# A change to a kernel

A Trainium2 kernel in raw Bass. Each change is traced through the code before it is run; then its result is given, and at the end why.

## The inputs

The reference program's inputs, by name, type and shape:

~~~text
x: float32 [32, 512, 512]
ctx_1024: float32 [32, 77, 512]
L0_xattn_Wq: float32 [512, 1024]
L0_xattn_bq: float32 [1024]
L0_xattn_Wk: float32 [512, 1024]
L0_xattn_bk: float32 [1024]
L0_xattn_Wv: float32 [512, 1024]
L0_xattn_bv: float32 [1024]
L0_xattn_Wo: float32 [1024, 512]
L0_xattn_bo: float32 [512]
L0_xattn_ln_gamma: float32 [512]
L0_xattn_ln_beta: float32 [512]
~~~

## The kernel

This version passes the check below. Parts that the changes do not touch are left out, as marked.

~~~python
from contextlib import ExitStack
import concourse.bass as bass
from concourse import mybir
F32 = mybir.dt.float32
F32R = mybir.dt.float32r
ALU = mybir.AluOpType
ACT = mybir.ActivationFunctionType
AX_X = mybir.AxisListType.X
P = 128
EPS = 1e-5
def three_passes(nc, out, stationary, moving, first, last):
    (s_hi, s_lo), (m_hi, m_lo) = stationary, moving
# ... lines 13 to 17 left out
def build_kernel(nc, x, ctx_in, wq, bq, wk, bk, wv, bv, wo, bo, gamma, beta, out):
    B, S, D = x.shape
    KEYS = ctx_in.shape[1]
    H = wq.shape[1]
    DH = 64
    PAIRS = H // P
    DC = D // P
    QT = S // P
# ... lines 26 to 30 left out
    RT = GROUP // P
    HALF = H // 2
    W2 = 2 * KEYS
    K_SCALE = float(DH) ** -0.5
    assert K_SCALE == 0.125 and D == 512 and S == 512 and H == 1024
# ... lines 36 to 38 left out
    with ExitStack() as whole:
        def sem(name):
            return whole.enter_context(nc.semaphore(name))
        def sb(stack, name, shape, dt=F32):
            return stack.enter_context(nc.sbuf_tensor(name, shape, dt))
        banks = [whole.enter_context(nc.psum_tensor(f"bank{i}", [P, 512], F32)) for i in range(8)]
        wq_s = sb(whole, "wq_s", [P, 2, DC, H], F32R)
        wo_s = sb(whole, "wo_s", [P, 2, PAIRS, D], F32R)
        ident = sb(whole, "ident", [P, P])
        gam = sb(whole, "gam", [P, DC])
        bet = sb(whole, "bet", [P, DC])
# ... lines 50 to 57 stand in the diff
    HALF = g["HALF"]
    wq_s, wo_s, ident, gam, bet, bq_c, minus_half, eps_c = (
        g["wq_s"], g["wo_s"], g["ident"], g["gam"], g["bet"], g["bq_c"], g["minus_half"], g["eps_c"])
    wq, wk, wv, wo, bq, bk, bv = g["wq"], g["wk"], g["wv"], g["wo"], g["bq"], g["bk"], g["bv"]
    k_dram, v_dram, ctx_rows = g["k_dram"], g["v_dram"], g["ctx_rows"]
    with ExitStack() as st:
        wk_s = sb(st, "wk_s", [P, 2, DC, H], F32R)
        wv_s = sb(st, "wv_s", [P, 2, DC, H], F32R)
        w_raw = sb(st, "w_raw", [P, 2, H])
        c_n = sb(st, "c_n", [P, RT, D])
        c_T = sb(st, "c_T", [P, 2, DC, P])
        c_s = sb(st, "c_s", [P, 2, DC, GROUP], F32R)
# ... lines 70 to 74 left out
        stats = sb(st, "c_stats", [P, RT, 6])
        mv = sb(st, "c_mv", [P, RT, 2])
        counts = sb(st, "c_counts", [P, 1])
        var_eps = sb(st, "c_var_eps", [P, RT])
        rstd = sb(st, "c_rstd", [P, RT])
        ps_k = [banks[0], banks[1]]
        ps_v = [[banks[2], banks[3]], [banks[4], banks[5]]]
        ps_t = [banks[6], banks[7]]
# ... lines 83 to 106 left out
        chunks = [(w.rearrange("(c p) n -> c p n", p=P)[c], [ws[:, i, c, :] for i in range(2)])
                  for w, ws in ((wk, wk_s), (wv, wv_s), (wq, wq_s)) for c in range(DC)]
        chunks += [(wo.rearrange("(c a p) n -> c p a n", p=P, a=2)[c],
                    [wo_s[:, i, 2 * c:2 * c + 2, :] for i in range(2)]) for c in range(PAIRS // 2)]
        EARLY = 2 * DC
        block = st.enter_context(nc.Block())
        @block.sync
        def _(sp):
            def load_context(row, t):
                sp.dma_start(c_n[:, t, :], ctx_rows[bass.ds(row, P), :]).then_inc(ctx_loaded[t], 16)
            def load_weight(n):
                if n >= 2:
                    sp.wait_ge(w_split, n - 1)
                dst = w_raw[:, n % 2, :]
                if n >= 3 * DC:
                    dst = dst.rearrange("p (a n) -> p a n", a=2)
                sp.dma_start(dst, chunks[n][0]).then_inc(w_loaded[n % 2], 16)
# ... lines 124 to 135 stand in the diff
                if not last:
                    next_rows = [offset(sp, r * STEP + STEP + t * P) for t in range(RT)]
                    for t in range(RT):
                        sp.wait_ge(c_transposed, RT * r + t + 1)
                        load_context(next_rows[t], t)
                if first:
                    for n in range(EARLY, len(chunks)):
                        load_weight(n)
# ... lines 144 to 149 stand in the diff
        @block.gpsimd
        def _(pool):
            pool.memset(ident[:, :], 0.0).then_inc(consts_made, 1)
            pool.memset(minus_half[:, :], -0.5).then_inc(consts_made, 1)
            pool.memset(eps_c[:, :], EPS).then_inc(consts_made, 1)
            pool.wait_ge(consts_made, 3)
            pool.affine_select(out=ident[:, :], in_=ident[:, :], compare_op=ALU.not_equal, fill=1.0, base=0,
                               pattern=[[-1, P]], channel_multiplier=1).then_inc(consts_made, 1)
            def rstd_of(r):
                pool.wait_ge(c_aggregated, RT * (r + 1))
                pool.tensor_tensor(var_eps[:, :], mv[:, :, 1], eps_c[:, 0:RT], ALU.add).then_inc(c_var_eps, 1)
                pool.wait_ge(c_var_eps, r + 1)
                pool.tensor_tensor(rstd[:, :], var_eps[:, :], minus_half[:, 0:RT], ALU.pow).then_inc(c_rstd_done, 1)
# ... lines 163 to 168 stand in the diff
                for t in range(RT):
                    dve.wait_ge(ctx_loaded[t], 16 * (r + 1))
                    nc.vector.bn_stats(stats[:, t, :], c_n[:, t, :]).then_inc(c_stats_done, 1)
                dve.wait_ge(c_stats_done, RT * (r + 1))
                nc.vector.tensor_copy(counts[:, :], stats[:, RT - 1, 0:1]).then_inc(c_counted, 1)
                for t in range(RT):
                    nc.vector.bn_aggr(mv[:, t, :], stats[:, t, :]).then_inc(c_aggregated, 1)
            def normalise(r):
                for t in range(RT):
                    dve.wait_ge(c_rstd_done, r + 1)
                    nc.vector.tensor_scalar(c_n[:, t, :], c_n[:, t, :], mv[:, t, 0:1], rstd[:, t:t + 1],
                                            ALU.subtract, ALU.mult).then_inc(c_normed, 1)
            def split_weight(n):
                raw = w_raw[:, n % 2, :]
                if n >= 3 * DC:
                    raw = raw.rearrange("p (a n) -> p a n", a=2)
                hi, lo = chunks[n][1]
# ... lines 186 to 188 left out
                nc.vector.tensor_tensor(lo, raw, hi.bitcast(F32), ALU.subtract).then_inc(w_split, 1)
            def split_context(r, t):
                cols = slice(t * P, (t + 1) * P)
                dve.wait_ge(cT_ready, (RT * r + t + 1) * DC)
                nc.vector.tensor_copy(c_s[:, 0, :, cols], c_T[:, t % 2]).then_inc(c_rounded, 1)
                dve.wait_ge(c_rounded, RT * r + t + 1)
                nc.vector.tensor_tensor(c_s[:, 1, :, cols], c_T[:, t % 2], c_s[:, 0, :, cols].bitcast(F32),
                                        ALU.subtract).then_inc(c_split, 1)
# ... lines 197 to 204 stand in the diff
                split_weight(2 + t)
            for n in range(2 + RT, EARLY):
# ... lines 207 to 218 stand in the diff
                        if t >= 2:
                            dve.wait_ge(v_stored[t % 2], 16 * ((RT // 2) * r + 1))
                        elif not first:
                            dve.wait_ge(v_stored[t % 2], 16 * (RT // 2) * r)
                        nc.vector.tensor_tensor(v_st[:, t % 2, n * HALF:(n + 1) * HALF], ps_v[t % 2][n][:, :],
# ... lines 224 to 229 stand in the diff
            group(GROUPS - 1, False, True)
        @block.scalar
        def _(act):
            def evacuate_transposed(r, t):
                act.wait_ge(c_transposed, RT * r + t + 1)
                for c in range(DC):
                    if c == 0:
                        if t >= 2:
                            act.wait_ge(c_split, RT * r + t - 1)
                        elif type(r) is not int or r > 0:
                            act.wait_ge(c_split, RT * r + t - 1)
                    nc.scalar.activation(c_T[:, t % 2, c, :], ps_t[t % 2][:, c * P:(c + 1) * P], ACT.Identity,
                                         bias=bet[:, c:c + 1], scale=gam[:, c:c + 1]).then_inc(cT_ready, 1)
# ... lines 243 to 246 left out
            def group(r, first, last):
                rows = [offset(act, r * STEP + t * P) for t in range(RT)]
                for m in range(PAIRS):
# ... lines 250 to 254 left out
                    nc.scalar.activation(k_st[:, m % 2, :], ps_k[m % 2][:, :], ACT.Identity,
                                         bias=bk_8[:, m:m + 1], scale=K_SCALE).then_inc(k_ready, 1)
# ... lines 257 to 270 left out
        def _(pe):
            def transpose_tile(r, t, start):
# ... lines 273 to 275 left out
                for c in range(DC):
                    last = nc.tensor.transpose(ps_t[t % 2][:, c * P:(c + 1) * P], c_n[:, t, c * P:(c + 1) * P],
# ... lines 278 to 282 left out
            def group(r, first, last):
                pe.wait_ge(c_split, RT * (r + 1))
                for m in range(PAIRS):
# ... lines 286 to 288 left out
                    for c in range(DC):
                        if first and m == 0:
                            pe.wait_ge(w_split, c + 1)
                        mm = three_passes(nc, ps_k[m % 2][:, :], (wk_s[:, 0, c, cols], wk_s[:, 1, c, cols]),
                                          (c_s[:, 0, c, :], c_s[:, 1, c, :]), c == 0, c == DC - 1)
                    mm.then_inc(k_projected, 1)
                for t in range(RT):
                    rows = slice(t * P, (t + 1) * P)
                    for n in range(2):
# ... lines 298 to 300 left out
                        for c in range(DC):
                            if first and t == 0 and n == 0:
                                pe.wait_ge(w_split, DC + c + 1)
                            mm = three_passes(nc, ps_v[t % 2][n][:, :], (c_s[:, 0, c, rows], c_s[:, 1, c, rows]),
                                              (wv_s[:, 0, c, cols], wv_s[:, 1, c, cols]), c == 0, c == DC - 1)
# ... lines 306 to 311 stand in the diff
            group(GROUPS - 1, False, True)
def attend(nc, sem, sb, banks, g):
    B, S, D, KEYS, H = g["B"], g["S"], g["D"], g["KEYS"], g["H"]
    DH, PAIRS, DC, QT, W2 = g["DH"], g["PAIRS"], g["DC"], g["QT"], g["W2"]
# ... lines 316 to 329 stand in the diff
        k_s = sb(st, "k_s", [P, 2, PAIRS, W2], F32R)
        v_in = sb(st, "v_in", [KEYS, PAIRS, 2, DH])
        v_s = sb(st, "v_s", [KEYS, 2, PAIRS, PV], F32R)
        prob = sb(st, "prob", [P, 2, QT, 2, KEYS])
        pT_s = sb(st, "pT_s", [KEYS, 2, 2, 2, S], F32R)
        o_s = sb(st, "o_s", [P, 2, PAIRS, S], F32R)
        o_out = sb(st, "o_out", [P, 2, D])
        bo_b = sb(st, "bo_b", [P, D])
# ... lines 338 to 371 stand in the diff
        vb_split = sem("vb_split")
        q_projected = sem("q_projected")
        q_hi = sem("q_hi")
        q_lo = sem("q_lo")
# ... lines 376 to 383 left out
        o_ready = sem("o_ready")
        o_hi = sem("o_hi")
        o_lo = sem("o_lo")
# ... lines 387 to 393 stand in the diff
        def _(sp):
            def load_x(row, dst, loaded):
                sp.dma_start(dst[:, :, :], x_rows[bass.ds(row, S), :].rearrange("(t p) d -> p t d", p=P)).then_inc(loaded, 16)
            def load_k(key):
                sp.dma_start(k_in[:, :, :], k_dram[:, :, bass.ds(key, KEYS)].rearrange("m p c -> p m c")).then_inc(k_loaded, 16)
            def load_v(key):
                sp.dma_start(v_in[:, :, :, :], v_dram[bass.ds(key, KEYS), :].rearrange("k (m a d) -> k m a d", m=PAIRS, a=2)).then_inc(v_loaded, 16)
            def store_out(b, rows):
# ... lines 402 to 408 stand in the diff
            load_x(0, x_bo, x_reloaded)
            def batch(b, first, last):
                if not last:
                    next_row, next_key = offset(sp, b * S + S), offset(sp, b * KEYS + KEYS)
                if not first:
# ... lines 414 to 420 stand in the diff
                    sp.wait_ge(vb_split, b + 1)
                    load_v(next_key)
                if not first:
                    store_out(b - 1, out_row)
                    load_x(row, x_bo, x_reloaded)
            batch(0, True, False)
            with sp.Fori(1, B - 1) as b:
                batch(b, False, False)
            batch(B - 1, False, True)
            store_out(B - 1, [(B - 1) * S + t * P for t in range(QT)])
            for s in range(2):
                sp.wait_ge(out_stored[s], 16 * (QT // 2) * B)
        @block.gpsimd
        def _(pool):
# ... lines 435 to 445 stand in the diff
                    pool.tensor_tensor(x_bo[:, t, :], x_bo[:, t, :], bo_b[:, :], ALU.add).then_inc(residual_ready, 1)
            def values_low(b):
                pool.wait_ge(vb_rounded, b + 1)
                pool.tensor_tensor(v_halves[1], v_in[:, :, :, :], v_halves[0].bitcast(F32), ALU.subtract).then_inc(vb_split, 1)
            def divide(b, p):
                for h in range(2):
                    pr = prob[:, p % 2, 2 * h:2 * h + 2].rearrange("p t a k -> p (t a) k")
# ... lines 453 to 508 stand in the diff
                    dve.wait_ge(scores_ready, 2 * PAIRS * b)
                for a in range(2):
                    rows, cols = slice(a * DH, (a + 1) * DH), slice(a * KEYS, (a + 1) * KEYS)
                    nc.vector.tensor_copy(k_s[rows, 0, :, cols], k_in[rows]).then_inc(kb_rounded, 1)
                for a in range(2):
                    rows, cols = slice(a * DH, (a + 1) * DH), slice(a * KEYS, (a + 1) * KEYS)
                    dve.wait_ge(kb_rounded, 2 * b + a + 1)
                    nc.vector.tensor_tensor(k_s[rows, 1, :, cols], k_in[rows], k_s[rows, 0, :, cols].bitcast(F32),
                                            ALU.subtract).then_inc(kb_split, 1)
            def query_low(b, p):
                j = PAIRS * b + p
                dve.wait_ge(q_hi, j + 1)
                nc.vector.scalar_tensor_tensor(out=q_s[:, p % 2, 1, :], in0=ps_proj[Q_BANK[p]][:, :],
                                               scalar=bq_c[:, p:p + 1], in1=q_s[:, p % 2, 0, :].bitcast(F32),
                                               op0=ALU.add, op1=ALU.subtract).then_inc(q_lo, 1)
            def maxima(b, p):
                for h in range(2):
                    dve.wait_ge(scores_ready, 2 * (PAIRS * b + p) + h + 1)
                    nc.vector.tensor_reduce(neg_max[:, p % 2, 2 * h:2 * h + 2, :].rearrange("p t a -> p (t a)"),
                                            ps_s[h][:, 0:2 * W2].rearrange("p (t k) -> p t k", k=KEYS),
                                            AX_X, ALU.max, negate=True).then_inc(max_ready, 1)
            def reciprocals(b, p):
                for h in range(2):
                    dve.wait_ge(exp_ready, 2 * (PAIRS * b + p) + h + 1)
                    nc.vector.reciprocal(recip[:, p % 2, 2 * h:2 * h + 2, :], sums[:, p % 2, 2 * h:2 * h + 2, :]).then_inc(recip_ready, 1)
            def probs_low(b, p):
                for a in range(2):
                    dve.wait_ge(pT_hi, 2 * (PAIRS * b + p) + a + 1)
                    nc.vector.tensor_tensor(pT_s[:, p % 2, a, 1, :], ps_pT[a][0:KEYS, :],
                                            pT_s[:, p % 2, a, 0, :].bitcast(F32), ALU.subtract).then_inc(pT_lo, 1)
            def output_low(b, p):
# ... lines 540 to 615 stand in the diff
                if not (first and p < 2):
                    act.wait_ge(scores_ready, 2 * j - 2)
                nc.scalar.activation(q_s[:, p % 2, 0, :], ps_proj[Q_BANK[p]][:, :], ACT.Identity,
                                     bias=bq_c[:, p:p + 1]).then_inc(q_hi, 1)
            def exponentials(b, p, first):
                j = PAIRS * b + p
                if not (first and p < 2):
                    act.wait_ge(probs_transposed, 2 * j - 2)
                for h in range(2):
                    act.wait_ge(max_ready, 2 * j + h + 1)
                    for n in range(4):
                        t, a = 2 * h + n // 2, n % 2
                        last = nc.scalar.activation(prob[:, p % 2, t, a, :], ps_s[h][:, n * KEYS:(n + 1) * KEYS], ACT.Exp,
                                                    bias=neg_max[:, p % 2, t, a:a + 1],
                                                    accum_out=sums[:, p % 2, t, a:a + 1])
                    last.then_inc(exp_ready, 1)
            def probs_high(b, p, first):
                j = PAIRS * b + p
                for a in range(2):
                    act.wait_ge(probs_transposed, 2 * j + a + 1)
# ... lines 636 to 705 stand in the diff
            def score(b, p, n, first):
                j = PAIRS * b + p
                t, way = n // 3, n % 3
                h = t // 2
                if n == 0:
                    pe.wait_ge(q_lo, j + 1)
# ... lines 712 to 716 left out
                mm = nc.tensor.matmul(ps_s[h][:, (t % 2) * W2:(t % 2 + 1) * W2], q_s[:, p % 2, q_part, t * P:(t + 1) * P],
                                      k_s[:, k_part, p, :], start=way == 0, stop=way == 2)
                if n % 6 == 5:
                    mm.then_inc(scores_ready, 1)
            def transpose_prob(b, p, n, first):
# ... lines 722 to 727 left out
                mm = nc.tensor.transpose(ps_pT[a][0:KEYS, t * P:(t + 1) * P], prob[:, p % 2, t, a, :], ident[:, :])
                if t == QT - 1:
                    mm.then_inc(probs_transposed, 1)
            def scores(b, p, first):
                for n in range(3 * QT):
                    score(b, p, n, first)
            def transpose_probs(b, p, first):
                for n in range(2 * QT):
                    transpose_prob(b, p, n, first)
            def scores_and_transposes(b, p, b2, p2, first):
                ahead = QT
                for n in range(3 * QT):
                    score(b, p, n, first)
                    if n >= ahead:
                        transpose_prob(b2, p2, n - ahead, first)
            def weigh_values(b, p, first):
# ... lines 744 to 748 left out
                for a in range(2):
                    pe.wait_ge(pT_lo, 2 * j + a + 1)
                    cols = slice(a * DH, a * DH + P)
                    mm = three_passes(nc, ps_o[p % 2][:, :], (v_s[:, 0, p, cols], v_s[:, 1, p, cols]),
                                      (pT_s[:, p % 2, a, 0, :], pT_s[:, p % 2, a, 1, :]), a == 0, a == 1)
                mm.then_inc(o_ready, 1)
            def project_output(b, is_last):
                for t in range(QT):
                    if t == 0:
                        pe.wait_ge(o_lo, PAIRS * (b + 1))
                    if t < 2:
                        if not is_last:
                            pe.wait_ge(q_lo, PAIRS * (b + 1) + 2 + t)
                    else:
                        pe.wait_ge(out_ready, QT * b + t - 1)
                    rows = slice(t * P, (t + 1) * P)
                    for p in range(PAIRS):
# ... lines 766 to 803 stand in the diff
            project_output(B - 1, True)
def kernel(**inputs):
# ... lines 806 to 826 left out
~~~

## The check

Each version is built for the chip and then run in the instruction-level simulator with its race detector on. The run must end, and the outputs must be finite and agree with the reference within bounds. A version can fail by a data race, a semaphore race, a deadlock, NaN or inf, wrong values, a read of memory that it has not written, or a refusal by the build. The simulator fills memory that was never written with NaN and refuses most reads of bytes that still belong to an earlier tile.

## Change 1, to the kernel above

~~~diff
--- before.py
+++ after.py
@@ -50,8 +50,45 @@
         bq_c = sb(whole, "bq_c", [P, PAIRS])
         minus_half = sb(whole, "minus_half", [P, 4])
         eps_c = sb(whole, "eps_c", [P, 4])
+        x_in = sb(whole, "x_in", [P, QT, D])
+        x_n = sb(whole, "x_n", [P, QT, D])
+        x_stats = sb(whole, "x_stats", [P, QT, 6])
+        x_counts = sb(whole, "x_counts", [P, 1])
+        x_mv = sb(whole, "x_mv", [P, QT, 2])
+        x_var = sb(whole, "x_var", [P, QT])
+        x_rstd = sb(whole, "x_rstd", [P, QT])
+        x_loaded = sem("x_loaded")
+        x_stats_done = sem("x_stats_done")
+        x_counted = sem("x_counted")
+        x_aggregated = sem("x_aggregated")
+        x_var_eps = sem("x_var_eps")
+        x_rstd_done = sem("x_rstd_done")
+        x_normed = sem("x_normed")
+        x_transposed = sem("x_transposed")
+        xT_ready = sem("xT_ready")
         project_context(nc, sem, sb, banks, locals())
         attend(nc, sem, sb, banks, locals())
+def x_statistics(nc, dve, g, b):
+    for t in range(g["QT"]):
+        dve.wait_ge(g["x_loaded"], 16 * (b + 1))
+        nc.vector.bn_stats(g["x_stats"][:, t, :], g["x_in"][:, t, :]).then_inc(g["x_stats_done"], 1)
+def x_aggregate(nc, dve, g, b):
+    QT = g["QT"]
+    dve.wait_ge(g["x_stats_done"], QT * (b + 1))
+    nc.vector.tensor_copy(g["x_counts"][:, :], g["x_stats"][:, QT - 1, 0:1]).then_inc(g["x_counted"], 1)
+    for t in range(QT):
+        nc.vector.bn_aggr(g["x_mv"][:, t, :], g["x_stats"][:, t, :]).then_inc(g["x_aggregated"], 1)
+def x_inverse_deviation(nc, pool, g, b):
+    QT = g["QT"]
+    pool.wait_ge(g["x_aggregated"], QT * (b + 1))
+    pool.tensor_tensor(g["x_var"][:, :], g["x_mv"][:, :, 1], g["eps_c"][:, 0:QT], ALU.add).then_inc(g["x_var_eps"], 1)
+    pool.wait_ge(g["x_var_eps"], b + 1)
+    pool.tensor_tensor(g["x_rstd"][:, :], g["x_var"][:, :], g["minus_half"][:, 0:QT], ALU.pow).then_inc(g["x_rstd_done"], 1)
+def x_normalise(nc, dve, g, b):
+    for t in range(g["QT"]):
+        dve.wait_ge(g["x_rstd_done"], b + 1)
+        nc.vector.tensor_scalar(g["x_n"][:, t, :], g["x_in"][:, t, :], g["x_mv"][:, t, 0:1], g["x_rstd"][:, t:t + 1],
+                                ALU.subtract, ALU.mult).then_inc(g["x_normed"], 1)
 def project_context(nc, sem, sb, banks, g):
     B, D, H, PAIRS, DC, ROWS = g["B"], g["D"], g["H"], g["PAIRS"], g["DC"], g["ROWS"]
     GROUP, GROUPS, STEP, RT, K_SCALE = g["GROUP"], g["GROUPS"], g["STEP"], g["RT"], g["K_SCALE"]
@@ -124,12 +161,9 @@
             load_context(0, 0)
             for dst, src in ((gam, g["gamma"]), (bet, g["beta"]), (bq_c, bq), (bk_c, bk)):
                 sp.dma_start(dst[:, :], src).then_inc(consts_loaded, 16)
-            load_weight(0)
-            load_context(P, 1)
-            load_weight(1)
-            for t in range(2, RT):
+            for t in range(1, RT):
                 load_context(t * P, t)
-            for n in range(2, EARLY):
+            for n in range(EARLY):
                 load_weight(n)
             sp.dma_start(bv_b[:, :], bv.rearrange("(a n) -> a n", a=1).to_broadcast([P, H])).then_inc(bv_loaded, 16)
             def group(r, first, last):
@@ -144,6 +178,7 @@
             group(0, True, False)
             with sp.Fori(1, GROUPS - 1) as r:
                 group(r, False, False)
+            sp.dma_start(g["x_in"][:, :, :], g["x"].rearrange("b s d -> (b s) d")[0:g["S"], :].rearrange("(t p) d -> p t d", p=P)).then_inc(g["x_loaded"], 16)
             for s in range(2):
                 sp.wait_ge(k_stored[s], 16 * (PAIRS // 2) * GROUPS)
                 sp.wait_ge(v_stored[s], 16 * (RT // 2) * GROUPS)
@@ -163,6 +198,7 @@
             rstd_of(0)
             with pool.Fori(1, GROUPS) as r:
                 rstd_of(r)
+            x_inverse_deviation(nc, pool, g, 0)
         @block.vector
         def _(dve):
             def statistics(r):
@@ -197,8 +233,8 @@
             dve.wait_ge(consts_loaded, 64)
             nc.vector.tensor_scalar(bk_8[:, :], bk_c[:, :], K_SCALE, None, ALU.mult).then_inc(bk_scaled, 1)
             statistics(0)
+            normalise(0)
             split_weight(0)
-            normalise(0)
             split_weight(1)
             for t in range(RT):
                 split_context(0, t)
@@ -207,12 +243,16 @@
                 split_weight(n)
             dve.wait_ge(bv_loaded, 16)
             def group(r, first, last):
+                if not last:
+                    statistics(r + 1)
+                    normalise(r + 1)
+                else:
+                    x_statistics(nc, dve, g, 0)
+                    x_aggregate(nc, dve, g, 0)
+                    x_normalise(nc, dve, g, 0)
                 if first:
                     for m in range(PAIRS):
                         split_weight(EARLY + m)
-                if not last:
-                    statistics(r + 1)
-                    normalise(r + 1)
                 for t in range(RT):
                     for n in range(2):
                         dve.wait_ge(v_projected, 2 * RT * r + 2 * t + n + 1)
@@ -224,6 +264,11 @@
                                                 bv_b[:, n * HALF:(n + 1) * HALF], ALU.add).then_inc(v_ready, 1)
                     if not last:
                         split_context(r + 1, t)
+                if last:
+                    for c in range(DC):
+                        dve.wait_ge(g["x_transposed"], c + 1)
+                        nc.vector.tensor_scalar(g["x_in"][:, c, :], ps_t[c % 2][:, :], gam[:, c:c + 1], bet[:, c:c + 1],
+                                                ALU.mult, ALU.add).then_inc(g["xT_ready"], 1)
             group(0, True, False)
             with dve.Fori(1, GROUPS - 1) as r:
                 group(r, False, False)
@@ -306,6 +351,14 @@
                         mm.then_inc(v_projected, 1)
                     if not last:
                         transpose_tile(r + 1, t, False)
+                    else:
+                        pe.wait_ge(g["x_normed"], g["QT"])
+                        if t >= 2:
+                            pe.wait_ge(g["xT_ready"], t - 1)
+                        for q in range(g["QT"]):
+                            mm = nc.tensor.transpose(ps_t[t % 2][:, q * P:(q + 1) * P],
+                                                     g["x_n"][:, q, t * P:(t + 1) * P], ident[:, :])
+                        mm.then_inc(g["x_transposed"], 1)
             group(0, True, False)
             with pe.Fori(1, GROUPS - 1) as r:
                 group(r, False, False)
@@ -316,14 +369,13 @@
     wq_s, wo_s, ident, gam, bet, bq_c, minus_half, eps_c = (
         g["wq_s"], g["wo_s"], g["ident"], g["gam"], g["bet"], g["bq_c"], g["minus_half"], g["eps_c"])
     x, bo, out, k_dram, v_dram = g["x"], g["bo"], g["out"], g["k_dram"], g["v_dram"]
+    x_in, x_n = g["x_in"], g["x_n"]
+    x_loaded, x_normed, x_transposed, xT_ready = g["x_loaded"], g["x_normed"], g["x_transposed"], g["xT_ready"]
     x_rows = x.rearrange("b s d -> (b s) d")
     out_rows = out.rearrange("b s d -> (b s) d")
     PV = 3 * DH
     with ExitStack() as st:
-        x_in = sb(st, "x_in", [P, QT, D])
         x_bo = sb(st, "x_bo", [P, QT, D])
-        x_n = sb(st, "x_n", [P, QT, D])
-        x_T = sb(st, "x_T", [P, 2, S])
         x_s = sb(st, "x_s", [P, 2, DC, S], F32R)
         q_s = sb(st, "q_s", [P, 2, 2, S], F32R)
         k_in = sb(st, "k_in", [P, PAIRS, KEYS])
@@ -338,34 +390,20 @@
         neg_max = sb(st, "neg_max", [P, 2, QT, 2])
         sums = sb(st, "sums", [P, 2, QT, 2])
         recip = sb(st, "recip", [P, 2, QT, 2])
-        stats = sb(st, "x_stats", [P, QT, 6])
-        mv = sb(st, "x_mv", [P, QT, 2])
-        counts = sb(st, "x_counts", [P, 1])
-        var_eps = sb(st, "x_var_eps", [P, QT])
-        rstd = sb(st, "x_rstd", [P, QT])
         v_halves = [v_s[:, i].rearrange("k m (a d) -> k m a d", a=3)[:, :, 0:3:2, :] for i in range(2)]
         ps_proj = [banks[0], banks[1]]
         ps_s = [banks[2], banks[3]]
         ps_pT = [banks[4], banks[5]]
         ps_o = [banks[6], banks[7]]
         bo_loaded = sem("bo_loaded")
-        x_loaded = sem("x_loaded")
         x_reloaded = sem("x_reloaded")
         k_loaded = sem("k_loaded")
         v_loaded = sem("v_loaded")
         zeroed = sem("zeroed")
-        x_stats_done = sem("x_stats_done")
-        x_aggregated = sem("x_aggregated")
-        x_var_eps = sem("x_var_eps")
-        x_counted = sem("x_counted")
-        x_rstd_done = sem("x_rstd_done")
-        x_normed = sem("x_normed")
         residual_ready = sem("residual_ready")
-        x_transposed = sem("x_transposed")
-        xT_even = sem("xT_even")
-        xT_odd = sem("xT_odd")
         x_rounded = sem("x_rounded")
-        x_split = sem("x_split")
+        x_split_v = sem("x_split_v")
+        x_split_g = sem("x_split_g")
         kb_rounded = sem("kb_rounded")
         kb_split = sem("kb_split")
         vb_rounded = sem("vb_rounded")
@@ -387,7 +425,7 @@
         out_projected = sem("out_projected")
         out_ready = sem("out_ready")
         out_stored = [sem("out_stored0"), sem("out_stored1")]
-        Q_BANK = [0, 1, 0, 1, 0, 1, 0, 1]
+        Q_BANK = [0, 1, 0, 1, 1, 1, 1, 1]
         OUT_BANK = [1, 0, 1, 0]
         block = st.enter_context(nc.Block())
         @block.sync
@@ -402,7 +440,6 @@
                 for t in range(QT):
                     sp.wait_ge(out_ready, QT * b + t + 1)
                     sp.dma_start(out_rows[bass.ds(rows[t], P), :], o_out[:, t % 2, :]).then_inc(out_stored[t % 2], 16)
-            load_x(0, x_in, x_loaded)
             sp.dma_start(bo_b[:, :], bo.rearrange("(a n) -> a n", a=1).to_broadcast([P, D])).then_inc(bo_loaded, 16)
             load_k(0)
             load_v(0)
@@ -414,7 +451,8 @@
                     row = offset(sp, b * S)
                     out_row = [offset(sp, b * S + (t * P - S)) for t in range(QT)]
                 if not last:
-                    sp.wait_ge(x_normed, QT * (b + 1))
+                    sp.wait_ge(x_split_v, DC // 2 * (b + 1))
+                    sp.wait_ge(x_split_g, DC // 2 * (b + 1))
                     load_x(next_row, x_in, x_loaded)
                     sp.wait_ge(kb_split, 2 * b + 2)
                     load_k(next_key)
@@ -435,11 +473,11 @@
             pool.memset(k_s[:, :, :, :].bitcast(F32), 0.0).then_inc(zeroed, 1)
             pool.memset(v_s[:, :, :, :].bitcast(F32), 0.0).then_inc(zeroed, 1)
             pool.wait_ge(zeroed, 2)
-            def rstd_of(b):
-                pool.wait_ge(x_aggregated, QT * (b + 1))
-                pool.tensor_tensor(var_eps[:, :], mv[:, :, 1], eps_c[:, 0:QT], ALU.add).then_inc(x_var_eps, 1)
-                pool.wait_ge(x_var_eps, b + 1)
-                pool.tensor_tensor(rstd[:, :], var_eps[:, :], minus_half[:, 0:QT], ALU.pow).then_inc(x_rstd_done, 1)
+            def x_low(b):
+                for c in range(DC // 2, DC):
+                    pool.wait_ge(x_rounded, DC * b + c + 1)
+                    pool.tensor_tensor(x_s[:, 1, c, :], x_in[:, c, :], x_s[:, 0, c, :].bitcast(F32),
+                                       ALU.subtract).then_inc(x_split_g, 1)
             def residual(b, tiles):
                 for t in tiles:
                     pool.wait_ge(x_reloaded, 16 * (b + 1))
@@ -453,56 +491,53 @@
                     rc = recip[:, p % 2, 2 * h:2 * h + 2].rearrange("p t a -> p (t a)")
                     pool.wait_ge(recip_ready, 2 * (PAIRS * b + p) + h + 1)
                     pool.tensor_tensor(pr, pr, rc[:, :, None].to_broadcast([P, 4, KEYS]), ALU.mult).then_inc(probs_ready, 1)
-            rstd_of(0)
+            x_low(0)
             pool.wait_ge(bo_loaded, 16)
             def batch(b, first, last):
-                divide(b, 0)
-                values_low(b)
-                divide(b, 1)
-                if not last:
-                    rstd_of(b + 1)
-                for p in range(2, PAIRS):
-                    divide(b, p)
+                if not first:
+                    divide(b - 1, 7)
+                for p in range(1, PAIRS):
+                    if p == 7 and not last:
+                        x_low(b + 1)
+                    divide(b, p - 1)
+                    if p == 2:
+                        values_low(b)
+                        if not last:
+                            x_inverse_deviation(nc, pool, g, b + 1)
                     if 3 <= p < 3 + QT:
                         residual(b, [p - 3])
             batch(0, True, False)
             with pool.Fori(1, B - 1) as b:
                 batch(b, False, False)
             batch(B - 1, False, True)
+            divide(B - 1, 7)
         @block.vector
         def _(dve):
-            def statistics(b, tiles):
-                for t in tiles:
-                    dve.wait_ge(x_loaded, 16 * (b + 1))
-                    nc.vector.bn_stats(stats[:, t, :], x_in[:, t, :]).then_inc(x_stats_done, 1)
+            def statistics(b):
+                x_statistics(nc, dve, g, b)
             def aggregate(b):
-                dve.wait_ge(x_stats_done, QT * (b + 1))
-                nc.vector.tensor_copy(counts[:, :], stats[:, QT - 1, 0:1]).then_inc(x_counted, 1)
-                for t in range(QT):
-                    nc.vector.bn_aggr(mv[:, t, :], stats[:, t, :]).then_inc(x_aggregated, 1)
-            def normalise_x(b, tiles):
-                for t in tiles:
-                    dve.wait_ge(x_rstd_done, b + 1)
-                    nc.vector.tensor_scalar(x_n[:, t, :], x_in[:, t, :], mv[:, t, 0:1], rstd[:, t:t + 1],
-                                            ALU.subtract, ALU.mult).then_inc(x_normed, 1)
+                x_aggregate(nc, dve, g, b)
+            def normalise_x(b):
+                x_normalise(nc, dve, g, b)
             def values_high(b, first):
                 dve.wait_ge(v_loaded, 16 * (b + 1))
                 if not first:
                     dve.wait_ge(o_ready, PAIRS * b)
                 nc.vector.tensor_copy(v_halves[0], v_in[:, :, :, :]).then_inc(vb_rounded, 1)
-            def split_x(b, chunks):
-                for c in chunks:
-                    if c % 2:
-                        dve.wait_ge(x_transposed, DC * b + c + 1)
-                        nc.vector.tensor_scalar(x_T[:, 1, :], ps_proj[1][:, :], gam[:, c:c + 1], bet[:, c:c + 1],
-                                                ALU.mult, ALU.add).then_inc(xT_odd, 1)
-                        dve.wait_ge(xT_odd, DC // 2 * b + c // 2 + 1)
-                    else:
-                        dve.wait_ge(xT_even, DC // 2 * b + c // 2 + 1)
-                    nc.vector.tensor_copy(x_s[:, 0, c, :], x_T[:, c % 2, :]).then_inc(x_rounded, 1)
+            def shift_x(b, c):
+                dve.wait_ge(x_transposed, DC * b + c + 1)
+                nc.vector.tensor_scalar(x_in[:, c, :], ps_proj[0][:, :], gam[:, c:c + 1], bet[:, c:c + 1],
+                                        ALU.mult, ALU.add).then_inc(xT_ready, 1)
+            def round_x(b):
+                dve.wait_ge(q_projected, PAIRS * b)
+                for c in range(DC):
+                    dve.wait_ge(xT_ready, DC * b + c + 1)
+                    nc.vector.tensor_copy(x_s[:, 0, c, :], x_in[:, c, :]).then_inc(x_rounded, 1)
+            def x_low(b):
+                for c in range(DC // 2):
                     dve.wait_ge(x_rounded, DC * b + c + 1)
-                    nc.vector.tensor_tensor(x_s[:, 1, c, :], x_T[:, c % 2, :], x_s[:, 0, c, :].bitcast(F32),
-                                            ALU.subtract).then_inc(x_split, 1)
+                    nc.vector.tensor_tensor(x_s[:, 1, c, :], x_in[:, c, :], x_s[:, 0, c, :].bitcast(F32),
+                                            ALU.subtract).then_inc(x_split_v, 1)
             def split_keys(b, first):
                 dve.wait_ge(k_loaded, 16 * (b + 1))
                 if not first:
@@ -540,76 +575,67 @@
                 dve.wait_ge(o_hi, PAIRS * b + p + 1)
                 nc.vector.tensor_tensor(o_s[:, 1, p, :], ps_o[p % 2][:, :], o_s[:, 0, p, :].bitcast(F32),
                                         ALU.subtract).then_inc(o_lo, 1)
-            def add_residual(b, first):
-                for t in range(QT):
+            def add_residual(b, tiles):
+                for t in tiles:
                     dve.wait_ge(out_projected, QT * b + t + 1)
                     dve.wait_ge(residual_ready, QT * b + t + 1)
                     if t >= 2:
                         dve.wait_ge(out_stored[t % 2], 16 * ((QT // 2) * b + 1))
-                    elif not first:
+                    elif type(b) is not int or b > 0:
                         dve.wait_ge(out_stored[t % 2], 16 * (QT // 2) * b)
                     nc.vector.tensor_tensor(o_out[:, t % 2, :], ps_proj[OUT_BANK[t]][:, :], x_bo[:, t, :],
                                             ALU.add).then_inc(out_ready, 1)
-            statistics(0, range(QT))
-            aggregate(0)
-            normalise_x(0, range(QT))
-            split_x(0, range(DC))
+            for c in range(DC):
+                nc.vector.tensor_copy(x_s[:, 0, c, :], x_in[:, c, :]).then_inc(x_rounded, 1)
+            x_low(0)
             dve.wait_ge(zeroed, 2)
             def batch(b, first, last):
-                split_keys(b, first)
-                query_low(b, 0)
-                if not first:
-                    probs_low(b - 1, 6)
-                query_low(b, 1)
-                if not first:
-                    probs_low(b - 1, 7)
-                    output_low(b - 1, 6)
-                maxima(b, 0)
-                reciprocals(b, 0)
-                query_low(b, 2)
-                if not first:
-                    output_low(b - 1, 7)
-                values_high(b, first)
-                maxima(b, 1)
-                reciprocals(b, 1)
-                probs_low(b, 0)
-                if not last:
-                    statistics(b + 1, range(QT))
-                    aggregate(b + 1)
-                    normalise_x(b + 1, range(QT))
-                if not first:
-                    add_residual(b - 1, False)
-                for p in range(3, PAIRS):
+                for p in range(PAIRS):
+                    one, two, three = (None if first and p < lag else (b - (p < lag), (p - lag) % PAIRS) for lag in (1, 2, 3))
+                    if p == 7 and not last:
+                        round_x(b + 1)
                     query_low(b, p)
-                    maxima(b, p - 1)
-                    reciprocals(b, p - 1)
-                    probs_low(b, p - 2)
+                    if p == 2 and not first:
+                        output_low(*three)
+                    if one:
+                        maxima(*one)
                     if p == 7 and not last:
-                        split_x(b + 1, range(0, 2))
-                    output_low(b, p - 3)
-                maxima(b, 7)
-                if not last:
-                    split_x(b + 1, range(2, DC))
-                reciprocals(b, 7)
-                output_low(b, 5)
+                        x_low(b + 1)
+                    if p == 0:
+                        split_keys(b, first)
+                    if one:
+                        reciprocals(*one)
+                    if two:
+                        probs_low(*two)
+                    if p != 2 and three:
+                        output_low(*three)
+                    if 3 <= p < 3 + DC and not last:
+                        shift_x(b + 1, p - 3)
+                    if p == 2:
+                        values_high(b, first)
+                        if not last:
+                            statistics(b + 1)
+                            aggregate(b + 1)
+                        if not first:
+                            add_residual(b - 1, [0])
+                        if not last:
+                            normalise_x(b + 1)
+                        if not first:
+                            add_residual(b - 1, range(1, QT))
             batch(0, True, False)
             with dve.Fori(1, B - 1) as b:
                 batch(b, False, False)
             batch(B - 1, False, True)
+            maxima(B - 1, 7)
+            reciprocals(B - 1, 7)
             probs_low(B - 1, 6)
+            output_low(B - 1, 5)
             probs_low(B - 1, 7)
             output_low(B - 1, 6)
             output_low(B - 1, 7)
-            add_residual(B - 1, False)
+            add_residual(B - 1, range(QT))
         @block.scalar
         def _(act):
-            def scale_x(b, chunks, first):
-                for c in chunks:
-                    act.wait_ge(x_transposed, DC * b + c + 1)
-                    if not (first and c < 2):
-                        act.wait_ge(x_split, DC * b + c - 1)
-                    nc.scalar.activation(x_T[:, 0, :], ps_proj[0][:, :], ACT.Identity,
-                                         bias=bet[:, c:c + 1], scale=gam[:, c:c + 1]).then_inc(xT_even, 1)
             def query_high(b, p, first):
                 j = PAIRS * b + p
                 act.wait_ge(q_projected, j + 1)
@@ -636,70 +662,63 @@
                     if not (first and p < 2):
                         act.wait_ge(o_ready, j - 1)
                     nc.scalar.activation(pT_s[:, p % 2, a, 0, :], ps_pT[a][0:KEYS, :], ACT.Copy).then_inc(pT_hi, 1)
-            def output_high(b, p, first):
+            def output_high(b, p):
                 act.wait_ge(o_ready, PAIRS * b + p + 1)
-                if not first:
+                if type(b) is not int or b > 0:
                     act.wait_ge(out_projected, QT * b)
                 nc.scalar.activation(o_s[:, 0, p, :], ps_o[p % 2][:, :], ACT.Copy).then_inc(o_hi, 1)
-            scale_x(0, range(0, DC, 2), True)
             def batch(b, first, last):
-                query_high(b, 0, first)
-                if not first:
-                    probs_high(b - 1, 6, False)
-                query_high(b, 1, first)
-                if not first:
-                    probs_high(b - 1, 7, False)
-                    output_high(b - 1, 6, True)
-                exponentials(b, 0, first)
-                query_high(b, 2, first)
-                if not first:
-                    output_high(b - 1, 7, True)
-                exponentials(b, 1, first)
-                probs_high(b, 0, first)
-                for p in range(3, PAIRS):
+                for p in range(PAIRS):
+                    one, two, three = (None if first and p < lag else (b - (p < lag), (p - lag) % PAIRS) for lag in (1, 2, 3))
                     query_high(b, p, first)
-                    exponentials(b, p - 1, first)
-                    probs_high(b, p - 2, first)
-                    if p == 7 and not last:
-                        scale_x(b + 1, [0], False)
-                    output_high(b, p - 3, first)
-                if not last:
-                    scale_x(b + 1, [2], False)
-                exponentials(b, 7, first)
-                output_high(b, 5, first)
+                    if p == 2 and not first:
+                        output_high(*three)
+                    if one:
+                        exponentials(*one, first)
+                    if two:
+                        probs_high(*two, first)
+                    if p != 2 and three:
+                        output_high(*three)
             batch(0, True, False)
             with act.Fori(1, B - 1) as b:
                 batch(b, False, False)
             batch(B - 1, False, True)
+            exponentials(B - 1, 7, False)
             probs_high(B - 1, 6, False)
+            output_high(B - 1, 5)
             probs_high(B - 1, 7, False)
-            output_high(B - 1, 6, True)
-            output_high(B - 1, 7, True)
+            output_high(B - 1, 6)
+            output_high(B - 1, 7)
         @block.tensor
         def _(pe):
-            def transpose_x(b, chunks, first):
-                for c in chunks:
-                    if c == 0:
-                        pe.wait_ge(x_normed, QT * (b + 1))
-                    if c < 2 and not first:
-                        pe.wait_ge(q_lo, PAIRS * b - 1 + c)
-                    if c >= 2:
-                        pe.wait_ge((xT_even, xT_odd)[c % 2], DC // 2 * b + 1)
-                    for t in range(QT):
-                        last = nc.tensor.transpose(ps_proj[c % 2][:, t * P:(t + 1) * P],
-                                                   x_n[:, t, c * P:(c + 1) * P], ident[:, :])
-                    last.then_inc(x_transposed, 1)
+            def transpose_x(b, c, first):
+                if c == 0:
+                    pe.wait_ge(x_normed, QT * (b + 1))
+                    if first:
+                        pe.wait_ge(q_lo, 3)
+                    else:
+                        pe.wait_ge(out_ready, QT * (b - 1))
+                else:
+                    pe.wait_ge(xT_ready, DC * b + c)
+                for t in range(QT):
+                    last = nc.tensor.transpose(ps_proj[0][:, t * P:(t + 1) * P],
+                                               x_n[:, t, c * P:(c + 1) * P], ident[:, :])
+                last.then_inc(x_transposed, 1)
             def project_queries(b, p, first):
-                if p in (2, 5, 6, 7) or (first and p in (3, 4)):
-                    pe.wait_ge(q_lo, PAIRS * b + p - 1)
-                elif p in (3, 4):
-                    pe.wait_ge(out_ready, QT * (b - 1) + p)
                 if p == 0:
-                    pe.wait_ge(xT_even, DC // 2 * (b + 1))
+                    pe.wait_ge(xT_ready, DC * (b + 1))
+                elif p == 3 and not first:
+                    pe.wait_ge(out_ready, QT * (b - 1) + 3)
+                elif p == 1 and not first:
+                    pe.wait_ge(q_lo, PAIRS * b)
+                elif p == 2:
+                    pe.wait_ge(q_lo, PAIRS * b + 1)
+                elif p >= 4 or p == 3:
+                    pe.wait_ge(q_lo, PAIRS * b + (2 if p == 3 else p))
                 cols = slice(p * P, (p + 1) * P)
                 for c in range(DC):
                     if p == 0:
-                        pe.wait_ge(x_split, DC * b + c + 1)
+                        pe.wait_ge((x_split_v, x_split_g)[c // 2], DC // 2 * b + c % 2 + 1)
                     mm = three_passes(nc, ps_proj[Q_BANK[p]][:, :], (wq_s[:, 0, c, cols], wq_s[:, 1, c, cols]),
                                       (x_s[:, 0, c, :], x_s[:, 1, c, :]), c == 0, c == DC - 1)
                 mm.then_inc(q_projected, 1)
@@ -766,38 +785,28 @@
                         mm = three_passes(nc, ps_proj[OUT_BANK[t]][:, :], (o_s[:, 0, p, rows], o_s[:, 1, p, rows]),
                                           (wo_s[:, 0, p, :], wo_s[:, 1, p, :]), p == 0, p == PAIRS - 1)
                     mm.then_inc(out_projected, 1)
-            transpose_x(0, range(DC), True)
             def batch(b, first, last):
-                project_queries(b, 0, first)
-                if not first:
-                    transpose_probs(b - 1, 6, False)
-                project_queries(b, 1, first)
-                if first:
-                    scores(b, 0, first)
-                else:
-                    scores_and_transposes(b, 0, b - 1, 7, False)
-                    weigh_values(b - 1, 6, False)
-                project_queries(b, 2, first)
-                if not first:
-                    weigh_values(b - 1, 7, False)
-                scores_and_transposes(b, 1, b, 0, first)
-                if not first:
-                    project_output(b - 1, False)
-                for p in range(3, PAIRS):
+                for p in range(PAIRS):
+                    one, two, three = (None if first and p < lag else (b - (p < lag), (p - lag) % PAIRS) for lag in (1, 2, 3))
                     project_queries(b, p, first)
-                    scores_and_transposes(b, p - 1, b, p - 2, first)
-                    if p == 7 and not last:
-                        transpose_x(b + 1, range(0, 2), False)
-                    weigh_values(b, p - 3, first)
-                scores(b, 7, first)
-                if not last:
-                    transpose_x(b + 1, range(2, DC), False)
-                weigh_values(b, 5, first)
+                    if p == 2 and not first:
+                        weigh_values(*three, first)
+                    if two:
+                        scores_and_transposes(*one, *two, first)
+                    elif one:
+                        scores(*one, first)
+                    if p != 2 and three:
+                        weigh_values(*three, first)
+                    if p == 2 and not first:
+                        project_output(b - 1, False)
+                    if 3 <= p < 3 + DC and not last:
+                        transpose_x(b + 1, p - 3, first)
             batch(0, True, False)
             with pe.Fori(1, B - 1) as b:
                 batch(b, False, False)
             batch(B - 1, False, True)
-            transpose_probs(B - 1, 6, False)
+            scores_and_transposes(B - 1, 7, B - 1, 6, False)
+            weigh_values(B - 1, 5, False)
             transpose_probs(B - 1, 7, False)
             weigh_values(B - 1, 6, False)
             weigh_values(B - 1, 7, False)
~~~

### Trace

1. Hunks in order.
- `build_kernel`: x_in, x_n, the x statistics buffers and nine x semaphores move to `whole`. Four x helper functions are added.
- Context SP: contexts 1..RT-1 load before all EARLY weights. x_in for batch 0 is loaded after the group loop.
- Context Pool: `x_inverse_deviation(0)` at the end.
- Context DVE: `normalise(0)` comes before `split_weight(0)`. statistics/normalise open each group, and the last group does the x work instead. A shift loop over `ps_t` into x_in, incrementing xT_ready, ends the last group.
- Context PE: the last group transposes x_n into `ps_t[t % 2]` after each v tile.
- `attend`: x_T is gone, x_split is divided into _v and _g, Q_BANK is changed, and all five engines' batch loops are rewritten with lags 1, 2, 3.

2. Space in the context phase. wq_s, wo_s, wk_s and wv_s take 32 KiB each, 128 in all. w_raw is 8, c_n 8, c_T 4, c_s 16. The staging tiles k_st, v_st and bv_b, read off their uses, come to about 4, 8 and 4. ident and the small tiles take about 1. That makes roughly 181, and x_in plus x_n add 16, giving about 197 KiB. The Trainium skill's SBUF page gives about 208 usable. The gap is over 5 KiB, so no refusal shows here.

3. Context prologue. Could SP and DVE block each other? SP loads the contexts with no wait. `load_weight(n)` waits w_split n-1 from n = 2. DVE runs statistics(0), normalise(0), then splits 0 and 1 and the rest to 7. Each weight load needs only earlier splits. In group(0) DVE's statistics(1) needs `ctx_loaded[t]` at 32. SP issues those loads after `c_transposed` reaches t+1, before the weights from EARLY on. PE makes those transposes from normalise(0). This moves forward.

4. Who loads x_in for the last group? SP's `group` runs for r = 0..GROUPS-2 only, then issues the x_in DMA, giving x_loaded 16. DVE in the last group waits `16 * (0 + 1)`. x_aggregated reaches 4. Pool, past all `rstd_of`, computes x_rstd. Then x_normed reaches 4. Here g is the locals() of `build_kernel`, so every name exists before use. The x statistics close.

5. Do the x transposes overwrite unread context transposes in `ps_t`? `pe.wait_ge(c_split, RT * (r + 1))` opens PE's group, and each split waits cT_ready, which ACT increments after reading the bank. The banks are free for the first two x chunks.

6. What lets PE reuse them at t = 2? The sizes first: `ps_k[m % 2][:, :]` is 512 wide and its moving operand is `c_s[:, 0, c, :]` of width GROUP, so GROUP = 512 and RT = 4. DC = 512/128 = 4. In the last group PE runs, for each t inside `for t in range(RT)`:
- two v projections, each incrementing v_projected;
- `pe.wait_ge(g["x_normed"], g["QT"])`;
- for t >= 2, `pe.wait_ge(g["xT_ready"], t - 1)`;
- four transposes, then `x_transposed` +1.

With R = 2*RT*r = 8r before the group:
- t=0: v_projected R+2, x_transposed 1.
- t=1: v_projected R+4, x_transposed 2.
- t=2: v_projected R+6, then the wait for xT_ready >= 1.

7. Who makes xT_ready 1? In this block the only increment is DVE's `.then_inc(g["xT_ready"], 1)` inside `if last: for c in range(DC)`. That `if last` stands at the indentation of `for t in range(RT):`, not of `if not last: split_context(r + 1, t)`. So it runs only after the whole v evacuation loop. DVE's trips there:
- t=0, waits v_projected R+1 and R+2: met.
- t=1, waits R+3 and R+4: met.
- t=2, waits R+5 and R+6: met. `v_stored[0]` is for v_ready work already done.
- t=3, n=0, waits `2 * RT * r + 2 * t + n + 1` = R+7.

PE gives R+7 only from t=3, n=0, which in its program stands after the blocked xT_ready wait. DVE would reach its first shift only after R+8. PE waits for DVE's first shift; DVE waits for PE's seventh v product.

8. Could something break this cycle? Each engine's waits are taken in its own program order, since each engine has its own instruction stream; the Trainium skill's architecture page says they synchronise only through semaphores. xT_ready starts at 0 and no other engine touches it in this block; the `shift_x` increments belong to `attend`, traced after this block. The left-out PE lines at 298 to 300 stand before the projection at each n and cannot increment xT_ready from DVE. The printed DVE loop is complete from the v_projected wait to the end of the last group. The cycle holds on every schedule, with r = GROUPS-1, whatever GROUPS is.

9. Could an earlier failure occur in the context phase? The x_n reads of t=0 and t=1 follow x_normed 4. x_in is not rewritten before the block. Both `ps_t` banks at t=0 and t=1 are covered by c_split. Operands: `tensor_scalar` with a PSUM input and an fp32 SBUF output on VectorE is legal, and Pool reads only SBUF. Nothing comes first.

10. The `attend` rewrite, in brief. Bank 0: `project_output` t=1 waits q_lo 8b+3, which covers query 2. The next-batch transpose c=0 waits out_ready `QT * (b - 1)` with its argument b+1, that is all of the previous outputs. c>=1 waits xT_ready DC*b+c. Query 0 waits DC*(b+1). Bank 1: p=3 waits out_ready for t=2, and p>=4 waits q_lo for p-1. These close.

11. x_s reuse: `round_x` waits q_projected PAIRS*b, so all eight projections are done. x_in reload waits both x_split_v and x_split_g at DC//2*(b+1), covering chunks 0,1 and 2,3. Pool's `x_low(b+1)` comes before `divide(b, 6)`, while DVE's `round_x` needs only PE's projection 7. No cycle shows there.

12. Weighing. The `attend` orders traced hold, and space fits. The certain fault is in the last context group: PE at t=2 waits for xT_ready 1, while DVE at t=3 waits for v_projected 8r+7. The forecast is a deadlock before `attend` is reached.

Verdict before the run: it deadlocks (chance of passing: 3 in 100).

### Result

The version deadlocked.

~~~text
DeadlockException: Deadlock detected!
simulate(): machine quiescent with 40 timeline(s) still parked — deadlock:
  core 0 I-1593: parked on SemWait { wait: SyncWait { sync_type: semaphore, id: 108, ant_name: Some("xT_ready"), wait_mode: sem_ge_imm, wait_value: Some(1), wait_reg: None }, receive_overhead_ns: 29 }
  core 0 I-1612: parked on DeviceA
~~~

## Trying a fix

Step 7 found it: I-1593, waiting for `xT_ready` at 1, fits PE's t = 2 wait; the I-1612 line is cut. A repair must shift chunk t after tile t's v sums, before DVE awaits more of them; this keeps PE's overlap. No other printed place has the slip.

~~~diff
--- before.py
+++ after.py
@@ -265,8 +265,7 @@
                     if not last:
                         split_context(r + 1, t)
-                if last:
-                    for c in range(DC):
-                        dve.wait_ge(g["x_transposed"], c + 1)
-                        nc.vector.tensor_scalar(g["x_in"][:, c, :], ps_t[c % 2][:, :], gam[:, c:c + 1], bet[:, c:c + 1],
+                    else:
+                        dve.wait_ge(g["x_transposed"], t + 1)
+                        nc.vector.tensor_scalar(g["x_in"][:, t, :], ps_t[t % 2][:, :], gam[:, t:t + 1], bet[:, t:t + 1],
                                                 ALU.mult, ALU.add).then_inc(g["xT_ready"], 1)
             group(0, True, False)
~~~

PE's transpose t needs only shift t - 2, which DVE now makes before awaiting tile t - 1's v sums, so the cycle is gone. RT and DC are both 4, so all chunks are shifted, and `x_transposed` follows every normalise that reads `x_in`. No space or count is added. The risk is the rewritten `attend`, which the deadlock hid; its printed waits close, but several left-out waits there are only inferred. Chance of passing: 85 in 100.

The patched version passed the check.

The run confirms that the deadlock is gone and that the check passes; the patched version was not run on a chip. The patch cures the fault and gives up no part of the change. Moving PE's transposes for t >= 2 behind its v loop would also serve, untested, so the "must" in "A repair must shift chunk t" is too strong. The forecast's "needs only shift t - 2" is false: each transpose also waits for `x_normed`. Its `attend` reading admits guessing at left-out waits.

## Why change 1 failed

Each engine takes its waits in its own program order, so a wait that an engine's partner can meet only after that engine's later work never ends. The Trainium skill's architecture page says engines synchronise only through semaphores, so a chip would hang on the same waits (not run). Before the change the x transposes stood in `attend`, and PE's v loop in the last context group had no wait on x work.

The trace in hindsight. The forecast of a deadlock was right; steps 6 and 7 decided it. Step 1 is false where it says "all five engines' batch loops are rewritten with lags 1, 2, 3": only DVE, ACT and PE use the three lags. Pool's loop only runs `divide` one step behind, among its other moves, and SP's keeps its form with its `x_normed` wait replaced by waits on `x_split_v` and `x_split_g`. Step 1 also says that nine x semaphores move: eight move, and `xT_ready` is new, in place of `xT_even` and `xT_odd`. Step 11's "needs only PE's projection 7" is false: `round_x` also waits for `xT_ready`, which DVE's own earlier shifts supply. Step 10's `out_ready` waits hold only after the first batch: in it the c = 0 transpose waits for `q_lo` at 3, and query 3 for `q_lo` at 2. Step 2's k_st, v_st and bv_b sizes rest on declarations left out, inferred from uses. Step 8 does not rest on the left-out lines before each v projection: the change does not touch them, so they cannot name the new `xT_ready`. The build ran, so the context space doubt is settled. The patched version's pass agrees with what steps 10 and 11 found of `attend`, which the patch leaves alone.

To carry over. When one engine's loop gains a wait on a second engine's later work, walk both program orders trip by trip. Check that the second engine reaches its increment before it waits, directly or through a third engine, for anything that the first issues after its own wait.
